# A change to a kernel

A Trainium2 kernel in Tile for eight cores. Each change is traced through the code before it is run; then its result is given, and at the end why.

## The inputs

From the reference program:

~~~python
kernel_name = 'mk_recurrent_d1_jaxref_r8_1aa4d4'
_drawn_inputs = setup_float32
def setup_float32(seed: int=0):
    np.random.seed(seed)
    _w = jnp.asarray
    def _L0_attn_setup():
        import jax, jax.numpy as jnp
        import numpy as np
        DIM = 128
        DIM_HEADS = 128
        HEADS = 8
        DHEAD = DIM_HEADS // HEADS
        EPS = 1e-06
        def _l2norm(t, axis=-1):
            n = jnp.sqrt(jnp.sum(t * t, axis=axis, keepdims=True))
            return t / jnp.maximum(n, 1e-12)
        key = jax.random.key(0)
        k1, k2, k3 = jax.random.split(key, 3)
        x = jax.random.normal(k1, (8, 512, DIM), dtype=jnp.float32)
        norm_weight = jnp.ones((DIM,), dtype=jnp.float32)
        w_qkv = jax.random.normal(k2, (3 * DIM_HEADS, DIM), dtype=jnp.float32) * (1.0 / np.sqrt(DIM))
        temperature = jnp.zeros((HEADS, 1, 1), dtype=jnp.float32)
        w_out = jax.random.normal(k3, (DIM, DIM_HEADS), dtype=jnp.float32) * (1.0 / np.sqrt(DIM_HEADS))
        return {'x': x, 'norm_weight': norm_weight, 'w_qkv': w_qkv, 'temperature': temperature, 'w_out': w_out}
    _L0_attn_in = _L0_attn_setup()
    def _L0_ffn_setup():
        import jax, jax.numpy as jnp
        import numpy as np
        B, S, D, E, F = (2, 256, 128, 8, 512)
        key = jax.random.key(0)
        ks = jax.random.split(key, 4)
        return {'hidden_states': jax.random.normal(ks[0], (B, S, D), dtype=jnp.float32), 'Wr': jax.random.normal(ks[1], (D, E), dtype=jnp.float32) * (1.0 / np.sqrt(D)), 'W1': jax.random.normal(ks[2], (E, D, F), dtype=jnp.float32) * (1.0 / np.sqrt(D)), 'b1': jnp.zeros((E, F), dtype=jnp.float32), 'W2': jax.random.normal(ks[3], (E, F, D), dtype=jnp.float32) * (1.0 / np.sqrt(F)), 'b2': jnp.zeros((E, D), dtype=jnp.float32)}
    _L0_ffn_in = _L0_ffn_setup()
    _d = {'L0_attn_x': _L0_attn_in['x'], 'L0_attn_norm_weight': _L0_attn_in['norm_weight'], 'L0_attn_w_qkv': _L0_attn_in['w_qkv'], 'L0_attn_temperature': _L0_attn_in['temperature'], 'L0_attn_w_out': _L0_attn_in['w_out'], 'L0_ffn_Wr': _L0_ffn_in['Wr'], 'L0_ffn_W1': _L0_ffn_in['W1'], 'L0_ffn_b1': _L0_ffn_in['b1'], 'L0_ffn_W2': _L0_ffn_in['W2'], 'L0_ffn_b2': _L0_ffn_in['b2']}
    _x0 = _d['L0_attn_x']
    _d['L0_attn_x'] = jax.random.normal(jax.random.fold_in(jax.random.key(0), 1), (2, 1024, 128), dtype=_x0.dtype)
    del _x0
    return _d
def setup_float32(seed=0):
    import zlib
    import numpy as np
    out = dict(_drawn_inputs(seed))
    spreads = {'L0_attn_norm_weight': (1.0, 0.6),
     'L0_attn_temperature': (0.0, 2.0),
     'L0_ffn_b1': (0.0, 0.8),
     'L0_ffn_b2': (0.0, 0.8)}
    factors = {}
    for name, (base, spread) in spreads.items():
        noise = np.random.default_rng([zlib.crc32(name.encode()), seed]).standard_normal(out[name].shape)
        drawn = base * np.exp(spread * noise) if base else spread * noise
        out[name] = jnp.asarray(drawn.astype(out[name].dtype))
    for name, factor in factors.items():
        out[name] = (out[name] * factor).astype(out[name].dtype)
    return out
def setup_inputs():
    return {k: jnp.asarray(v).astype(jnp.bfloat16) for k, v in setup_float32(0).items()}
~~~

## The kernel

This version passes the check below.

~~~python
from contextlib import ExitStack
import numpy as np
from concourse import bass, mybir
from concourse.libnrt import get_dma_mask_from_physical, logical_to_physical_core_id, PhysicalAddress
F32 = mybir.dt.float32
F16 = mybir.dt.float16
BF = mybir.dt.bfloat16
I32 = mybir.dt.int32
ACT = mybir.ActivationFunctionType
ALU = mybir.AluOpType
AX = mybir.AxisListType
ENG = mybir.EngineType
NE, FF, D, C = 8, 512, 128, 64
NS = NE * C
ROUNDS = 256 // C
FULL = int(np.float32(C).view(np.int32))
def input_shard_spec():
    return {"L0_attn_x": ("core_a", ("core_b", "hbm"), None)}
def kernel(tc, ins, outs):
    nc = tc.nc
    x, out = ins["L0_attn_x"], outs[0]
    wr, w1, w2 = ins["L0_ffn_Wr"], ins["L0_ffn_W1"], ins["L0_ffn_W2"]
    b1, b2 = ins["L0_ffn_b1"], ins["L0_ffn_b2"]
    wqkv, wout = ins["L0_attn_w_qkv"], ins["L0_attn_w_out"]
    nw, temp = ins["L0_attn_norm_weight"], ins["L0_attn_temperature"]
    V, S, G, T = nc.vector, nc.scalar, nc.gpsimd, nc.tensor
    with (
        tc.sbuf_pool(name="wk", bufs=1) as wk,
        tc.psum_pool(name="ps", bufs=8) as psp,
        tc.manual_schedule(engines={ENG.PE, ENG.Activation, ENG.DVE, ENG.Pool, ENG.SP}),
    ):
        def mm(o, l, r, **k):
            k.setdefault("start", True)
            k.setdefault("stop", True)
            T.matmul(o, lhsT=l, rhs=r, **k)
        def core(arm):
            first = arm.logical - arm.logical % 8
            return arm.logical % 8, lambda q: logical_to_physical_core_id(first + q, arm.node_id_4, trn_type="TRN2")
        def psum(shape, dt, name):
            return psp.tile(shape, dt, name=name, tag="ps")
        def sb(shape, dt, name):
            return wk.tile(shape, dt, name=name)
        x_sb = sb([128, 2, D], BF, "x_sb")
        wr_sb = sb([128, NE], BF, "wr_sb")
        wq_sb = sb([128, 3, D], BF, "wq_sb")
        wo_sb = sb([128, D], BF, "wo_sb")
        b1w = sb([128, FF], BF, "b1w")
        b2r = sb([128, D], BF, "b2r")
        nw_sb = sb([128, 1], BF, "nw_sb")
        tp_sb = sb([128, 1], BF, "tp_sb")
        w1_sb = [sb([128, 2, FF], BF, f"w1_{k}") for k in range(4)]
        w2_sb = [sb([128, 2, 4, D], BF, f"w2_{k}") for k in range(4)]
        def w1_load(k):
            nc.sync.dma_start(out=w1_sb[k][:], in_=w1[2 * k:2 * k + 2].rearrange("e d f -> d e f"))
        def w2_load(k, h=None):
            if h is None:
                nc.sync.dma_start(out=w2_sb[k][:], in_=w2[2 * k:2 * k + 2].rearrange("e (p c) d -> p e c d", c=4))
            else:
                nc.sync.dma_start(out=w2_sb[k][:, h], in_=w2[2 * k + h].rearrange("(p c) d -> p c d", c=4))
        nc.sync.dma_start(out=x_sb[:], in_=x.rearrange("o (p j) d -> p (o j) d", j=2))
        nc.sync.dma_start(out=wr_sb[:], in_=wr[:, :])
        nc.sync.dma_start(out=wq_sb[:], in_=wqkv.rearrange("(p t) c -> p t c", t=3))
        w1_load(0)
        w1_load(1)
        nc.sync.dma_start(out=b1w[64:72, :], in_=b1[:, :])
        nc.sync.dma_start(out=b1w[96:104, :], in_=b1[:, :])
        tv = temp[:, :, 0]
        nc.sync.dma_start(out=tp_sb[:], in_=bass.AP(tensor=tv.tensor, offset=tv.offset, ap=[[1, 8], [0, 16], [1, 1]]))
        w1_load(2)
        w1_load(3)
        w2_load(0)
        w2_load(1, 0)
        NP = 34
        gall = sb([128, 4, NP], F32, "gall")
        every = sb([128, 8, 2 * D], BF, "every")
        ident = sb([128, 128], BF, "ident")
        ones = sb([128, 128], BF, "ones")
        nones = sb([128, 128], BF, "nones")
        cm = sb([128, 128], BF, "cm")
        tri = sb([128, 128], BF, "tri")
        one = sb([1, 1], F32, "one")
        ee = sb([128, 1], F32, "ee")
        ev = sb([128, 2, 2], F32, "ev")
        base = sb([1, 2, NE], BF, "base")
        G.iota(base[:], pattern=[[0, 2], [-256, NE]], base=2048, channel_multiplier=0, allow_small_or_imprecise_dtypes=True)
        V.memset(one[:], 1.0)
        V.memset(ident[:], 1.0)
        G.affine_select(out=ident[:], in_=ident[:], compare_op=ALU.is_equal, fill=0.0, base=0,
                        pattern=[[-1, 128]], channel_multiplier=1)
        G.dma_start(out=nw_sb[:], in_=nw.rearrange("(p o) -> p o", o=1))
        for g in range(2):
            G.dma_start(out=b1w[32 * g:32 * g + 8, :], in_=b1[:, :])
        V.memset(tri[:], -1.0)
        V.memset(cm[:], 1.0 / 128.0)
        V.memset(ones[:], 1.0)
        V.memset(nones[:], -1.0)
        V.memset(ee[:], 2.718281828459045)
        V.memset(ev[:], -0.5)
        V.memset(every[:, 1:6, :], 0.0)
        far = sb([128, NP], F32, "far")
        V.memset(far[:], 0.0)
        warm = sb([1, 1], F32, "warm")
        S.activation(warm[:], one[:], ACT.Gelu)
        S.mul(b2r[:], ones[:], 0.0)
        S.mul(every[:, 6:8, :], ones[:, 0:1].broadcast_to([128, 512]).rearrange("p (r f) -> p r f", r=2), 0.0)
        G.affine_select(out=tri[:], in_=tri[:], compare_op=ALU.is_ge, fill=0.0, base=-1,
                        pattern=[[1, 128]], channel_multiplier=-1)
        eb8 = sb([128, 8, 1], F32, "eb8")
        eb = sb([128, 8, C], BF, "eb")
        V.reduce_sum(eb8[:, :, 0], ident[:].rearrange("p (g r) -> p r g", g=4)[:, 0:8, :], axis=AX.X)
        own = sb([128, 2, 1], F32, "own")
        V.reduce_sum(own[:, :, 0], ident[:].rearrange("p (a b j) -> p b a j", b=2, j=16), axis=AX.XY)
        V.tensor_scalar(far[:, 0:32].rearrange("p (b j) -> p b j", b=2), own[:].broadcast_to([128, 2, 16]), 1e14, -1e14,
                        ALU.mult, ALU.add)
        st = sb([128, 2, 6], F32, "st")
        mv = sb([128, 2, 2], F32, "mv")
        var = mv[:, :, 1]
        pp = psum([128, 2, NE], F32, "p_p")
        pxT = psum([128, 256], F32, "p_xT")
        pw = psum([128, NE], F32, "p_w")
        mm(pp[:], ones[0:1, :], base[:], stop=False)
        pk = psum([128, 512], F32, "p_keep")
        def keep(n):
            mm(pk[:, 0:n], ones[:], ones[:, 0:1].broadcast_to([128, n]))
        for n in (512, 512, 256, 128):
            keep(n)
        for j in range(2):
            mm(pxT[:, j * 128:(j + 1) * 128], x_sb[:, j, :], ident[:])
            V.bn_stats(st[:, j, :], x_sb[:, j, :])
        keep(256)
        mm(pw[:], cm[:], wr_sb[:])
        keep(256)
        keep(256)
        xT = sb([128, 256], BF, "xT")
        S.copy(xT[:], pxT[:])
        S.copy(eb[:], eb8[:].broadcast_to([128, 8, C]))
        nwf = sb([128, 1], F32, "nwf")
        S.copy(nwf[:], nw_sb[:])
        for j in range(2):
            V.bn_aggr(mv[:, j, :], st[:, j, :])
        vv = sb([128, 2, 2], F32, "vv")
        V.tensor_scalar(vv[:, 1, :], var, 1.0 + 1e-6, 1e-11, ALU.mult, ALU.add)
        wrc = sb([128, 2, NE], BF, "wrc")
        wrf = sb([128, NE], F32, "wrf")
        V.tensor_tensor(wrc[:, 0, :], wr_sb[:], pw[:], ALU.subtract)
        V.tensor_tensor(wrf[:], wr_sb[:], pw[:], ALU.subtract)
        r2 = sb([128, 2], F32, "r2")
        V.reciprocal(r2[:], vv[:, 1, :])
        V.tensor_tensor(wrc[:, 1, :], wrf[:], wrc[:, 0, :], ALU.subtract)
        rs = sb([128, 2, 2], F32, "rs")
        G.tensor_scalar(vv[:, 0, :], var, 1e-5, None, ALU.add)
        G.tensor_tensor(rs[:], vv[:], ev[:], ALU.pow)
        ion = sb([128, NE, C], F16, "ion")
        G.iota(ion[:], pattern=[[-256, NE], [-1, C]], base=2048, channel_multiplier=0, allow_small_or_imprecise_dtypes=True)
        exchanges = ExitStack()
        cc = exchanges.enter_context(tc.collective(replica_groups=[list(range(8))], shared_outs=[gall[:, 0:3, :], every[:]], sems=3))
        tpf = sb([128, 1], F32, "tpf")
        G.tensor_copy(tpf[:], tp_sb[:])
        et = sb([128, 1], F32, "et")
        G.tensor_tensor(et[:], ee[:], tpf[:], ALU.pow)
        xc = sb([128, 2, D], BF, "xc")
        xr = sb([128, 2, D], BF, "xr")
        for j in range(2):
            V.tensor_scalar(xc[:, j, :], x_sb[:, j, :], mv[:, j, 0:1], None, ALU.subtract)
        pwT = psum([128, 3, D], F32, "p_wT")
        for t in range(3):
            mm(pwT[:, t, :], wq_sb[:, t, :], ident[:])
        pl = psum([128, 2, NE], F32, "p_l")
        for j in range(2):
            for i in range(2):
                mm(pl[:, j, :], xT[:, j * 128:(j + 1) * 128], wrc[:, i, :], start=i == 0, stop=i == 1)
        keep(512)
        keep(128)
        mx = sb([128, 2, 1], F32, "mx")
        V.tensor_scalar(xr[:, 0, :], xc[:, 0, :], r2[:, 0:1], None, ALU.mult)
        V.reduce_max(mx[:, :, 0], pl[:], axis=AX.X)
        V.tensor_scalar(xr[:, 1, :], xc[:, 1, :], r2[:, 1:2], None, ALU.mult)
        pg = psum([128, 128], F32, "p_gram")
        for j in range(2):
            mm(pg[:], xc[:, j, :], xr[:, j, :], start=j == 0, stop=j == 1)
        wT = sb([128, 3 * D], BF, "wT")
        wTv = wT[:].rearrange("c (p t) -> c t p", t=3)
        S.mul(wTv[:, :, 0:86], pwT[:, :, 0:86], nwf[:])
        gram = sb([128, 128], BF, "gram")
        S.copy(gram[:], pg[:])
        mask = sb([128, 2, NE], BF, "mask")
        V.tensor_tensor(mask[:], pl[:], mx[:].broadcast_to([128, 2, NE]), ALU.is_equal)
        lc = sb([128, 2, NE], F32, "lc")
        S.copy(lc[:], pl[:])
        keep(96)
        mm(pp[:], tri[:], mask[:], start=False, stop=False)
        mm(pp[:, 1, :], nones[:], mask[:, 0, :], start=False)
        pct = psum([128, NE], F32, "p_ct")
        for j in range(2):
            mm(pct[:], ones[:], mask[:, j, :], start=j == 0, stop=j == 1)
        pxc = psum([128, 256], BF, "p_xcT")
        for j in range(2):
            T.transpose(pxc[:, j * 128:(j + 1) * 128], xc[:, j, :], ident[:])
        pt1 = [psum([128, 128], F32, f"p_t1{t}") for t in range(2)]
        for t in (1, 0):
            mm(pt1[t][:], gram[:], wT[:, t * D:(t + 1) * D])
        xcT = sb([128, 256], BF, "xcT")
        S.copy(xcT[:], pxc[:])
        xn = sb([128, 2, D], BF, "xn")
        for j in range(2):
            V.tensor_scalar(xn[:, j, :], xc[:, j, :], rs[:, 0, j:j + 1], None, ALU.mult)
        cd = sb([128, 2, NE], F32, "cd")
        code = sb([128, 2], F32, "code")
        for j in range(2):
            V.tensor_tensor_reduce(out=cd[:, j, :], in0=pp[:, j, :], in1=mask[:, j, :], scale=1.0, scalar=0.0,
                                   op0=ALU.mult, op1=ALU.max, accum_out=code[:, j:j + 1])
        flag = sb([1, 1], F32, "flag")
        V.reduce_max(flag[:], pct[0:1, :], axis=AX.X)
        phs = {}
        def banks(phs):
            for q in range(2):
                for g in range(4):
                    h, cp = g // 2, g % 2
                    r = slice(32 * g, 32 * g + 8)
                    mm(phs[h, cp][:, q, :], b1w[r, 2 * cp + q::4], eb[r, 4 * h:4 * h + 4, :], start=q == 0, stop=False)
        for h in range(2):
            for cp in range(2):
                phs[h, cp] = psum([128, 2, 256], F32, f"ph{h}{cp}")
        banks(phs)
        oh = sb([128, 2, NS], BF, "oh")
        ionf = ion[:].rearrange("p e c -> p (e c)")
        def one_hot(h, j):
            s = slice(h * 256, h * 256 + 256)
            V.tensor_scalar(oh[:, j, s], ionf[:, s], code[:, j:j + 1], None, ALU.is_equal)
        t1k = sb([128, 128], BF, "t1k")
        S.copy(t1k[:], pt1[1][:])
        S.mul(wTv[:, :, 86:128], pwT[:, :, 86:128], nwf[:])
        sq = sb([128, 2, D], BF, "sq")
        one_hot(0, 0)
        for t in range(2):
            V.tensor_tensor(sq[:, t, :], wT[:, t * D:(t + 1) * D], pt1[t][:], ALU.mult)
        S.copy(wo_sb[0:1, 0:1], sq[0:1, 1, 0:1])
        nc.sync.dma_start(out=wo_sb[:], in_=wout[:, :])
        nc.sync.dma_start(out=b2r[0:NE, :], in_=b2[:, :])
        w2_load(1, 1)
        w2_load(2)
        for h in range(2):
            w2_load(3, h)
        one_hot(0, 1)
        one_hot(1, 0)
        def gather(ps, o_, h, js=range(2)):
            for j in js:
                mm(ps[:], xn[:, j, :], o_[:, j, h * 256:(h + 1) * 256], start=j == 0, stop=j == 1)
        psel = [psum([128, 256], F32, f"p_sel{h}") for h in range(2)]
        pS = psum([128, NP], F32, "p_s")
        gather(psel[0], oh, 0, [0])
        for g in range(4):
            s = slice(32 * g, 32 * g + 32)
            mm(pS[s, 0:32], wT[:, s], t1k[:, s])
        for t in range(2):
            mm(pS[:, 32 + t:33 + t], sq[:, t, :], ones[:, 0:1])
        gather(psel[0], oh, 0, [1])
        pay = gall[:, 3, :]
        V.tensor_tensor(pay, pS[:], far[:], ALU.add)
        one_hot(1, 1)
        xs = sb([128, NS], BF, "xs")
        S.copy(xs[:, 0:256], psel[0][:])
        ly = sb([128, 2, NE], F32, "ly")
        for j in range(2):
            V.tensor_scalar(ly[:, j, :], lc[:, j, :], mx[:, j, :], rs[:, 0, j:j + 1], ALU.subtract, ALU.mult)
        th = sb([128, 2, NE], F32, "th")
        ht = sb([128, 2, 4, 256], BF, "ht")
        def up(ph, ht_, xs_, h, cp):
            for q in range(2):
                c = 2 * cp + q
                for e in range(4 * h, 4 * h + 4):
                    s = slice((e - 4 * h) * C, (e - 4 * h) * C + C)
                    mm(ph[:, q, s], w1_sb[e // 2][:, e % 2, c::4], xs_[:, e * C:e * C + C], start=False,
                       stop=q == 1 and e % 4 == 3)
            S.activation(ht_[:, h, 2 * cp:2 * cp + 2, :], ph[:], ACT.Gelu)
        gather(psel[1], oh, 1)
        S.copy(xs[:, 256:512], psel[1][:])
        pv = psum([128, 256], F32, "p_v")
        mm(pv[:], wT[:, 2 * D:3 * D], xcT[:])
        vT = sb([128, 256], BF, "vT")
        S.activation(th[:], ly[:], ACT.Tanh, scale=0.5)
        V.tensor_copy(vT[:], pv[:])
        dn = sb([128, 2, NE], F32, "dn")
        V.tensor_scalar(dn[:], th[:], -1.0, 1.0, ALU.mult, ALU.add)
        V.reciprocal(dn[:], dn[:])
        up(phs[0, 0], ht, xs, 0, 0)
        up(phs[0, 1], ht, xs, 0, 1)
        for arm in tc.SwitchCoreId([ENG.Pool], n=128):
            r, phys = core(arm)
            def near(d):
                return phys(r // 4 * 4 + (r + d) % 4)
            for d in range(1, 4):
                pa = PhysicalAddress.from_phys(near(d), node_id=arm.node_id_4)
                cc.remote_dma(gall[:, d - 1, :], pay, remote_sem=cc.sems[0], pid=pa.pnc, routing_id=pa.rid,
                              dma_engine_mask=get_dma_mask_from_physical(near(0), near(d)))
            n = sum(bin(get_dma_mask_from_physical(near(-d), near(0))).count("1") for d in range(1, 4))
            cc.wait_inc(cc.sems[0], n, acquire=[gall[:, 0:3, :]])
        accd = sb([128, 2, D], BF, "accd")
        G.memset(accd[:], 0.0)
        def transposed(po_, o_, q):
            for k in range(2):
                for j in range(2):
                    T.transpose(po_[:, k, j, :], o_[:, j, (2 * q + k) * 128:(2 * q + k + 1) * 128], ident[:])
        oht = sb([128, 4, 2, 128], BF, "oht")
        woT = sb([128, D], BF, "woT")
        poh = [psum([128, 2, 2, 128], BF, f"p_oh{q}") for q in range(2)]
        transposed(poh[0], oh, 0)
        pwo = psum([128, D], BF, "p_wo")
        T.transpose(pwo[:], wo_sb[:], ident[:])
        for cp in range(2):
            up(phs[1, cp], ht, xs, 1, cp)
        transposed(poh[1], oh, 1)
        val = nc.values_load(flag[0:1, 0:1].bitcast(I32), min_val=0,
                             max_val=2**31 - 1, skip_runtime_bounds_check_because="only compared with zero")
        ex = sb([128, 2, NE], F32, "ex")
        pm = sb([128, 2], F32, "pm")
        cf = sb([128, 2], F32, "cf")
        gs = sb([128, NP], F32, "gs")
        n2 = sb([128, 2], F32, "n2")
        rn = sb([128, 2], F32, "rn")
        V.reduce_sum(gs[:, 32:34], gall[:, :, 32:34].rearrange("p r f -> p f r"), axis=AX.X)
        V.tensor_scalar(n2[:], gs[:, 32:34], 1e-24, None, ALU.max)
        G.tensor_tensor(rn[:], n2[:], ev[:, 0, :], ALU.pow)
        V.reduce_sum(gs[:, 0:32], gall[:, :, 0:32].rearrange("p r f -> p f r"), axis=AX.X)
        V.tensor_scalar(gs[:, 0:32], gs[:, 0:32], et[:], 0.5, ALU.mult, ALU.mult)
        V.tensor_copy(oht[:, 0:2], poh[0][:])
        rk = sb([128, 32], F32, "rk")
        V.transpose(rk[:], rn[:, 1:2].broadcast_to([128, 32]))
        V.scalar_tensor_tensor(ex[:], th[:], 1.0, dn[:], ALU.add, ALU.mult)
        sim = sb([128, 32], F32, "sim")
        smx = sb([128, 1], F32, "smx")
        V.tensor_tensor_reduce(out=sim[:], in0=gs[:, 0:32], in1=rk[:], scale=rn[:, 0:1], scalar=-3e38, op0=ALU.mult,
                               op1=ALU.max, accum_out=smx[:])
        S.copy(woT[:], pwo[:])
        tt = sb([128, 32], F32, "tt")
        S.activation(tt[:], sim[:], ACT.Tanh, bias=smx[:], scale=-1.0)
        V.reduce_sum(pm[:], ex[:], axis=AX.X)
        V.tensor_copy(oht[:, 2:4], poh[1][:])
        dd = sb([128, 32], F32, "dd")
        V.tensor_scalar(dd[:], tt[:], 1.0, None, ALU.add)
        V.reciprocal(pm[:], pm[:])
        V.reciprocal(dd[:], dd[:])
        hp = sb([128, 2], F32, "hp")
        V.tensor_scalar(hp[:], pm[:], 0.5, None, ALU.mult)
        ex2 = sb([128, 32], F32, "ex2")
        sm = sb([128, 1], F32, "sm")
        V.scalar_tensor_tensor(ex2[:], tt[:], -1.0, dd[:], ALU.add, ALU.mult, accum_out=sm[:])
        V.tensor_tensor(cf[:], hp[:], rs[:, 1, :], ALU.mult)
        V.reciprocal(sm[:], sm[:])
        at = sb([128, 32], BF, "at")
        V.tensor_scalar(at[:], ex2[:], sm[:], None, ALU.mult)
        y = sb([128, 4, D], BF, "y")
        def down(po, ht_, k):
            for c in range(-1, 4):
                for h in range(2):
                    s = (2 * k + h) % 4 * C
                    if c < 0:
                        mm(po[h * 64:h * 64 + 64, :], eb[:, 2 * k + h, :], b2r[:], stop=False)
                    else:
                        mm(po[h * 64:h * 64 + 64, :], ht_[:, k // 2, c, s:s + C], w2_sb[k][:, h, c, :], start=False, stop=c == 3)
        po = []
        acc = []
        for k in range(4):
            po.append(psum([128, D], F32, f"po{k}"))
            down(po[k], ht, k)
            S.copy(y[:, k, :], po[k][:])
        acc = [psum([128, D], F32, f"acc{j}") for j in range(2)]
        for k in range(3):
            for j in range(2):
                mm(acc[j][:], oht[:, k, j, :], y[:, k, :], start=k == 0, stop=False)
        for j in range(2):
            mm(acc[j][:], oht[:, 3, j, :], y[:, 3, :], start=False)
        p1 = psum([128, 128], F32, "p_t1")
        for g in range(4):
            s = slice(32 * g, 32 * g + 32)
            mm(p1[s, :], at[s, :], woT[s, :])
        t1 = sb([128, 128], BF, "t1")
        V.tensor_copy(t1[:], p1[:])
        p3 = [psum([128, D], F32, f"p_so{j}") for j in range(2)]
        for j in range(2):
            mm(p3[j][:], vT[:, j * 128:(j + 1) * 128], t1[:])
        def finish(acc, p3, tz, az, g, o):
            for j in range(2):
                S.activation(tz[:, j, :], acc[j][:], ACT.Tanh, scale=hp[:, j:j + 1])
            S.mul(az[:], acc[1][:], cf[:, 1:2])
            V.scalar_tensor_tensor(tz[:, 0, :], tz[:, 0, :], 1.0, acc[0][:], ALU.add, ALU.mult)
            V.scalar_tensor_tensor(tz[:, 1, :], tz[:, 1, :], 1.0, az[:], ALU.add, ALU.mult)
            V.scalar_tensor_tensor(g[:, 0, :], p3[0][:], cf[:, 0:1], tz[:, 0, :], ALU.mult, ALU.mult)
            V.tensor_tensor(g[:, 1, :], p3[1][:], tz[:, 1, :], ALU.mult)
            for j in range(2):
                V.tensor_add(o[:, j, :], g[:, j, :], x_sb[:, j, :])
        def results(n):
            return (sb([128, 2, D], F32, f"tz{n}"), sb([128, D], F32, f"az{n}"), sb([128, 2, D], BF, f"g{n}"),
                    sb([128, 2, D], BF, f"o{n}"))
        res = results("")
        finish(acc, p3, *res)
        code_r = sb([128, 2], F32, "code_r")
        oh_r = sb([128, 2, NS], BF, "oh_r")
        xs_r = sb([128, NS], BF, "xs_r")
        ht_r = sb([128, 2, 4, 256], BF, "ht_r")
        oht_r = sb([128, 4, 2, 128], BF, "oht_r")
        y_r = sb([128, 4, D], BF, "y_r")
        with tc.If(val > FULL):
            V.tensor_copy(code_r[:], code[:])
            with tc.For_i(1, ROUNDS, 1):
                V.tensor_scalar(code_r[:], code_r[:], float(C), None, ALU.add)
                for j in range(2):
                    V.tensor_scalar(oh_r[:, j, :], ionf[:], code_r[:, j:j + 1], None, ALU.is_equal)
                for h in range(2):
                    pg = psum([128, 256], F32, f"p_g{h}_r")
                    gather(pg, oh_r, h)
                    V.tensor_copy(xs_r[:, h * 256:h * 256 + 256], pg[:])
                phr = {(h, cp): psum([128, 2, 256], F32, f"ph{h}{cp}_r") for h in range(2) for cp in range(2)}
                banks(phr)
                for h in range(2):
                    for cp in range(2):
                        up(phr[h, cp], ht_r, xs_r, h, cp)
                for q in range(2):
                    pr = psum([128, 2, 2, 128], BF, f"p_oh{q}_r")
                    transposed(pr, oh_r, q)
                    V.tensor_copy(oht_r[:, 2 * q:2 * q + 2], pr[:])
                for k in range(4):
                    pr = psum([128, D], F32, f"po{k}_r")
                    down(pr, ht_r, k)
                    S.copy(y_r[:, k, :], pr[:])
                for j in range(2):
                    pr = psum([128, D], F32, f"acc{j}_i")
                    for k in range(4):
                        mm(pr[:], oht_r[:, k, j, :], y_r[:, k, :], start=k == 0, stop=k == 3)
                    V.tensor_add(accd[:, j, :], accd[:, j, :], pr[:])
            acc_r = [psum([128, D], F32, f"acc{j}_r") for j in range(2)]
            p3_r = [psum([128, D], F32, f"p_so{j}_r") for j in range(2)]
            for j in range(2):
                mm(acc_r[j][:], ident[:], accd[:, j, :], stop=False)
                for k in range(4):
                    mm(acc_r[j][:], oht[:, k, j, :], y[:, k, :], start=False, stop=k == 3)
                mm(p3_r[j][:], vT[:, j * 128:(j + 1) * 128], t1[:])
            finish(acc_r, p3_r, *res)
        ov = out.rearrange("b t d -> (b t d)").rearrange("(r p f) -> p r f", r=8, p=128)
        def send(o):
            of = o[:].rearrange("p j d -> p (j d)")
            nc.sync.dma_start(out=ov[:, 0, :], in_=of)
            for arm in tc.SwitchCoreId([ENG.Pool], n=128):
                r, phys = core(arm)
                if r:
                    pa = PhysicalAddress.from_phys(phys(0), node_id=arm.node_id_4)
                    cc.remote_dma(every[:, r, :], of, remote_sem=cc.sems[1 + r // 4], pid=pa.pnc, routing_id=pa.rid,
                                  dma_engine_mask=get_dma_mask_from_physical(phys(r), phys(0)))
                else:
                    for half in range(2):
                        n = sum(bin(get_dma_mask_from_physical(phys(q), phys(0))).count("1")
                                for q in range(max(1, half * 4), half * 4 + 4))
                        cc.wait_inc(cc.sems[1 + half], n, acquire=[every[:, half * 4:half * 4 + 4, :]])
        send(res[3])
        exchanges.close()
        nc.sync.dma_start(out=ov[:, 1:4, :], in_=every[:, 1:4, :])
        nc.sync.dma_start(out=ov[:, 4:8, :], in_=every[:, 4:8, :])
~~~

## The check

Each version is built for the chip and then run in the instruction-level simulator with its race detector on. The run must end, and the outputs must be finite and agree with the reference within bounds. A version can fail by a data race, a semaphore race, a deadlock, NaN or inf, wrong values, a read of memory that it has not written, or a refusal by the build. The simulator fills memory that was never written with NaN and refuses most reads of bytes that still belong to an earlier tile. Tile gives a tile its slot at its first write; tiles of one tag take their slots in the order in which the code first writes them, while other ready work may be reordered; a deadlock over slots is found when the kernel is built. The race detector takes semaphore waits and drains, with what follows from them, as order. Queue order serves between TensorE's matmuls and transposes, except in the row-tile case below; on another engine it does not order a compute instruction's write after an earlier compute instruction's read, whatever the distance. It also counts as data races, when nothing orders them, two engines on one PSUM bank and 32-partition quadrant, reads included; two matmuls from different row tiles of one tiling mode into one bank and quadrant; and two Pool instructions in which different Q7 cores both read or both write the same 16 partitions, the cores being counted from each operand's start partition. A wait on an engine's compute instruction covers its earlier compute instructions. Most reads of SBUF or PSUM bytes last written under another tensor's name are refused, padding included.

## Change 1, to the kernel above

~~~diff
--- before.py
+++ after.py
@@ -62,14 +62,15 @@
         nc.sync.dma_start(out=wq_sb[:], in_=wqkv.rearrange("(p t) c -> p t c", t=3))
         w1_load(0)
         w1_load(1)
-        nc.sync.dma_start(out=b1w[64:72, :], in_=b1[:, :])
-        nc.sync.dma_start(out=b1w[96:104, :], in_=b1[:, :])
+        bv = b1[:, :]
+        nc.sync.dma_start(out=b1w[:].rearrange("(g r) f -> g r f", g=4)[:, 0:8, :],
+                          in_=bass.AP(tensor=bv.tensor, offset=bv.offset, ap=[[0, 4], [FF, 8], [1, FF]]))
         tv = temp[:, :, 0]
         nc.sync.dma_start(out=tp_sb[:], in_=bass.AP(tensor=tv.tensor, offset=tv.offset, ap=[[1, 8], [0, 16], [1, 1]]))
         w1_load(2)
         w1_load(3)
         w2_load(0)
-        w2_load(1, 0)
+        nc.sync.dma_start(out=wo_sb[:], in_=wout[:, :])
         NP = 34
         gall = sb([128, 4, NP], F32, "gall")
         every = sb([128, 8, 2 * D], BF, "every")
@@ -88,8 +89,6 @@
         G.affine_select(out=ident[:], in_=ident[:], compare_op=ALU.is_equal, fill=0.0, base=0,
                         pattern=[[-1, 128]], channel_multiplier=1)
         G.dma_start(out=nw_sb[:], in_=nw.rearrange("(p o) -> p o", o=1))
-        for g in range(2):
-            G.dma_start(out=b1w[32 * g:32 * g + 8, :], in_=b1[:, :])
         V.memset(tri[:], -1.0)
         V.memset(cm[:], 1.0 / 128.0)
         V.memset(ones[:], 1.0)
@@ -234,10 +233,9 @@
         one_hot(0, 0)
         for t in range(2):
             V.tensor_tensor(sq[:, t, :], wT[:, t * D:(t + 1) * D], pt1[t][:], ALU.mult)
-        S.copy(wo_sb[0:1, 0:1], sq[0:1, 1, 0:1])
-        nc.sync.dma_start(out=wo_sb[:], in_=wout[:, :])
+        S.copy(b2r[0:1, 0:1], sq[0:1, 0, 0:1])
         nc.sync.dma_start(out=b2r[0:NE, :], in_=b2[:, :])
-        w2_load(1, 1)
+        w2_load(1)
         w2_load(2)
         for h in range(2):
             w2_load(3, h)
@@ -246,12 +244,12 @@
         def gather(ps, o_, h, js=range(2)):
             for j in js:
                 mm(ps[:], xn[:, j, :], o_[:, j, h * 256:(h + 1) * 256], start=j == 0, stop=j == 1)
+        pS = psum([128, NP], F32, "p_s")
+        for g in range(4):
+            r = slice(32 * g, 32 * g + 32)
+            mm(pS[r, 0:32], wT[:, r], t1k[:, r])
         psel = [psum([128, 256], F32, f"p_sel{h}") for h in range(2)]
-        pS = psum([128, NP], F32, "p_s")
         gather(psel[0], oh, 0, [0])
-        for g in range(4):
-            s = slice(32 * g, 32 * g + 32)
-            mm(pS[s, 0:32], wT[:, s], t1k[:, s])
         for t in range(2):
             mm(pS[:, 32 + t:33 + t], sq[:, t, :], ones[:, 0:1])
         gather(psel[0], oh, 0, [1])
@@ -303,13 +301,13 @@
                     T.transpose(po_[:, k, j, :], o_[:, j, (2 * q + k) * 128:(2 * q + k + 1) * 128], ident[:])
         oht = sb([128, 4, 2, 128], BF, "oht")
         woT = sb([128, D], BF, "woT")
-        poh = [psum([128, 2, 2, 128], BF, f"p_oh{q}") for q in range(2)]
-        transposed(poh[0], oh, 0)
+        poh = psum([128, 4, 2, 128], BF, "p_oh")
+        for q in range(2):
+            transposed(poh[:, 2 * q:2 * q + 2], oh, q)
+        for cp in range(2):
+            up(phs[1, cp], ht, xs, 1, cp)
         pwo = psum([128, D], BF, "p_wo")
         T.transpose(pwo[:], wo_sb[:], ident[:])
-        for cp in range(2):
-            up(phs[1, cp], ht, xs, 1, cp)
-        transposed(poh[1], oh, 1)
         val = nc.values_load(flag[0:1, 0:1].bitcast(I32), min_val=0,
                              max_val=2**31 - 1, skip_runtime_bounds_check_because="only compared with zero")
         ex = sb([128, 2, NE], F32, "ex")
@@ -323,7 +321,7 @@
         G.tensor_tensor(rn[:], n2[:], ev[:, 0, :], ALU.pow)
         V.reduce_sum(gs[:, 0:32], gall[:, :, 0:32].rearrange("p r f -> p f r"), axis=AX.X)
         V.tensor_scalar(gs[:, 0:32], gs[:, 0:32], et[:], 0.5, ALU.mult, ALU.mult)
-        V.tensor_copy(oht[:, 0:2], poh[0][:])
+        V.tensor_copy(oht[:, 0:2], poh[:, 0:2])
         rk = sb([128, 32], F32, "rk")
         V.transpose(rk[:], rn[:, 1:2].broadcast_to([128, 32]))
         V.scalar_tensor_tensor(ex[:], th[:], 1.0, dn[:], ALU.add, ALU.mult)
@@ -334,19 +332,19 @@
         S.copy(woT[:], pwo[:])
         tt = sb([128, 32], F32, "tt")
         S.activation(tt[:], sim[:], ACT.Tanh, bias=smx[:], scale=-1.0)
-        V.reduce_sum(pm[:], ex[:], axis=AX.X)
-        V.tensor_copy(oht[:, 2:4], poh[1][:])
+        V.tensor_copy(oht[:, 2:4], poh[:, 2:4])
         dd = sb([128, 32], F32, "dd")
         V.tensor_scalar(dd[:], tt[:], 1.0, None, ALU.add)
+        V.reduce_sum(pm[:], ex[:], axis=AX.X)
+        V.reciprocal(dd[:], dd[:])
         V.reciprocal(pm[:], pm[:])
-        V.reciprocal(dd[:], dd[:])
         hp = sb([128, 2], F32, "hp")
-        V.tensor_scalar(hp[:], pm[:], 0.5, None, ALU.mult)
         ex2 = sb([128, 32], F32, "ex2")
         sm = sb([128, 1], F32, "sm")
         V.scalar_tensor_tensor(ex2[:], tt[:], -1.0, dd[:], ALU.add, ALU.mult, accum_out=sm[:])
+        V.tensor_scalar(hp[:], pm[:], 0.5, None, ALU.mult)
+        V.reciprocal(sm[:], sm[:])
         V.tensor_tensor(cf[:], hp[:], rs[:, 1, :], ALU.mult)
-        V.reciprocal(sm[:], sm[:])
         at = sb([128, 32], BF, "at")
         V.tensor_scalar(at[:], ex2[:], sm[:], None, ALU.mult)
         y = sb([128, 4, D], BF, "y")
~~~

### Trace

1. Hunks in order.
   - b1w: two SP loads (rows 64-71, 96-103) become one DMA. Its destination is `b1w[:].rearrange("(g r) f -> g r f", g=4)[:, 0:8, :]`, shape [4, 8, 512], and its source is [[0,4],[512,8],[1,512]].
   - SP: `w2_load(1, 0)` gives way to the full load of `wo_sb`.
   - Pool: the two loads of b1w rows 0-7 and 32-39 go.
   - ACT and SP: the one-element gate moves from `wo_sb` to `b2r`, and `w2_load(1)` is whole.
   - PE: the four `pS` quadrant matmuls come before `psel[0]`, with loop name `r` for `s`.
   - PE: two `p_oh` tiles become one [128, 4, 2, 128] BF tile, and `pwo` follows the last `up`.
   - DVE: the copies read slices of `poh`, and the `pm`, `dd`, `hp`, `cf` and `sm` operations are permuted.

2. Start with the gate on `b2r`. `S.mul(b2r[:], ones[:], 0.0)` writes all 128 rows. Then `S.copy(b2r[0:1, 0:1], sq[0:1, 0, 0:1])` writes one element, and the DMA writes rows 0-7. `sq[:, 0, :]` is written by the t=0 multiply, just above in program order. These are ordinary write dependencies on one named tile, tracked. The reader `down` then sees b2 in rows 0-7 and zeros below.

3. Is `wo_sb` written once and wholly before use? `nc.sync.dma_start(out=wo_sb[:], in_=wout[:, :])` is the only writer now, and `T.transpose(pwo[:], wo_sb[:], ident[:])` is its reader, behind the DMA's semaphore. `w2_load(1)` writes both halves of `w2_sb[1]`, which `down(po[1], ...)` reads. Complete.

4. PSUM slots, by first write: pp 1, pk 2, pxT 3, pw 4, pwT 5, pl 6, pg 7, pct 8, pxc 9, p_t11 10, p_t10 11, the four ph 12-15, pS 16, psel0 17, psel1 18, pv 19, poh 20, pwo 21, po 22-25, acc 26-27, p1 28, p3 29-30. Taking slots in rotation as a model:
   - pS follows pct, whose reader `V.reduce_max(flag...)` precedes the one_hots.
   - psel0 follows pxc, read by the xcT copy.
   - psel1 and pv follow the pt1 tiles, read by `t1k` and `sq`.
   - poh and pwo follow ph00 and ph01, freed by the first Gelus.
   - po0 and po1 follow ph10 and ph11, freed by the last Gelus, issued before `down`.
   - p1 follows poh, freed by the copy to `oht[:, 2:4]`.
   - p3 follows pwo and po0, freed by the `woT` and `y` copies.

   No slot waits on an instruction queued behind its own user. There is no cycle.

5. The `pS` order: `mm(pS[r, 0:32], wT[:, r], t1k[:, r])` has K=128, so one row tile and four column tiles. Every write uses start=True and nothing accumulates in this bank, so the bits cleared by the later column-32 and column-33 matmuls cost nothing. Does rebinding `r` disturb anything? `banks` has its own `r`, and `r, phys = core(arm)` rebinds it before `near` is called. It does not.

6. `poh` takes 4·2·128·2 = 2048 bytes, exactly one bank. `po_[:, k, j, :]` on the slice gives a [128, 128] output. Each transpose has an even count and an aligned start, so its pairs are whole words; the Trainium skill's PSUM page says such transposes never accumulate. Could `V.tensor_copy(oht[:, 0:2], poh[:, 0:2])` read while PE fills the other half? Both rounds of transposes stand earlier in program order, and the same-bank tracking of one tensor makes the copy wait for them. They need `one_hot(1, 1)`, far earlier on DVE. PE goes on to other banks.

7. DVE permutation: `reduce_sum(pm)` comes before `reciprocal(pm)`, then `hp`, then `cf`. `dd` is added, inverted, then used in `ex2` with `sm`. `reciprocal(sm)` follows, then `at`. Each value is written before its read and the arithmetic is unchanged.

8. Now the merged b1w load. The tile's row is FF = 512 elements, 1024 bytes. The destination in flat form is [[32·512, 4], [512, 8], [1, 512]]. Dim 0 moves 32 partitions, but dim 1, which is not leading, moves one whole partition. Can an SBUF-side DMA do that? The Trainium skill's DMA page states that such a pattern builds and runs but mis-addresses: the partition comes from dim 0 only, and later steps run inside that partition's row. Its exemption is a destination walked through a DGE shape register; nothing printed asks for one.

9. By hand, for g=0: r=0 puts 1024 bytes in partition 0 at b1w+0, as wanted. r=1 goes to partition 0 at b1w+1024, past the tile. A middle trip, r=4, goes to b1w+4096, and r=7 ends at b1w+8192. For g=3 the same happens in partition 96. So 7168 bytes past the tile are overwritten in partitions 0, 32, 64 and 96. If tiles lie in creation order, those bytes hold `b2r`, `nw_sb`, `tp_sb` and the first `w1` tiles, but the exact addresses are not printed.

10. Who else writes b1w rows 1-7, 33-39, 65-71 and 97-103? The old per-group loads did, each with one leading partition dim of 8. All four are gone and no memset covers b1w. Then `mm(phs[h, cp][:, q, :], b1w[r, 2 * cp + q::4], eb[...])` reads eight rows per group, seven of them unwritten and NaN-filled. The zeros in `eb` do not help, since 0·NaN is NaN.

11. The source repeats through step 0 with count 4, which is legal because a source may repeat. It lies in DRAM, where any dim may step. Only the destination is at fault.

12. Ranking. Under the stated DMA addressing, the out-of-tile write and the unwritten b1w rows come on every schedule. The stray bytes may also race with the w1 loads, which depends on unseen placement. If the pattern were taken flat, all 32 rows would be right and no other step would stop the kernel. The forecast is an out-of-bounds access and a read of unwritten b1w rows in `banks`, with a race over the neighbouring tiles as the next candidate.

Verdict before the run: it reads memory that it has not written, or goes out of bounds (chance of passing: 32 in 100).

### Result

The version read memory that it had not written, or went out of bounds.

~~~text
concourse.bass_interp.WorkerFailure: Worker process crashed during simulation: 1 (exit code 1), 2 (exit code 1), 3 (exit code 1), 4 (exit code 1), 5 (exit code 1), 6 (exit code 1), 7 (exit code 1), 8 (exit code 1)
Worker 1 raised ValueError: b1w_106: access pattern [[16384, 4], [1, 4096]] at element offset 0, with 2-byte elements, spans bytes [0, 8192) of each partition, counted from the tensor's first byte there, but the tensor's bytes there are [0, 1024). On trn2 a run past the end does not wrap into the next partition: it lands on whatever is allocated after the tensor in the same one. Keep the access inside the tensor, or allocate one tensor that covers the whole range
(The other workers' errors are in this exception's `raised`, and on stderr.)
~~~

## Trying a fix

Steps 8 and 9 found it: on `b1w` the message's `[[16384, 4], [1, 4096]]` is the four groups and eight merged 512-element rows, 8192 bytes against 1024. A repair can give each group's eight rows a leading partition dimension; four SP loads do so.

~~~diff
--- before.py
+++ after.py
@@ -63,7 +63,6 @@
         w1_load(0)
         w1_load(1)
-        bv = b1[:, :]
-        nc.sync.dma_start(out=b1w[:].rearrange("(g r) f -> g r f", g=4)[:, 0:8, :],
-                          in_=bass.AP(tensor=bv.tensor, offset=bv.offset, ap=[[0, 4], [FF, 8], [1, FF]]))
+        for g in range(4):
+            nc.sync.dma_start(out=b1w[32 * g:32 * g + 8, :], in_=b1[:, :])
         tv = temp[:, :, 0]
         nc.sync.dma_start(out=tp_sb[:], in_=bass.AP(tensor=tv.tensor, offset=tv.offset, ap=[[1, 8], [0, 16], [1, 1]]))
~~~

Each destination now starts at partition 32g, steps one row in its only partition dimension and stays within 1024 bytes, so every row that `banks` reads is written. Two more SP loads are issued, and no space is added. The crash came before the moved `wo_sb` load, the `b2r` gate and the one-bank `poh` could be judged; their dependencies look complete, so a hidden second fault is the smaller risk. Chance of passing: 88 in 100.

The patched version passed the check.

The run confirms that four loads with eight leading partitions each build, stay inside `b1w` and give right values; it was not made on a chip. The patch cures the fault. It gives up the single merged load but keeps the Pool queue free of these loads. "Two more SP loads" counts only the loads of `b1w`, against the first kernel; against the failing version there are three more. Over all SP loads the patched version has one more than the first kernel, 19 against 18, because `w2_load(1)` is now one load for two. Moving two of the four back to Pool would also mend it. No run tested the other hunks alone.

## Why change 1 failed

Only dim 0 of an SBUF-side DMA pattern selects partitions; later dims run along one partition. The rule is in the Trainium skill's page on DMA, which reports, as measured on trn2, that such a pattern builds, runs and puts the data in unrelated SBUF bytes, so the outputs on a chip would be wrong too. That page exempts only a destination walked through a DGE shape register, and nothing here asks for one. Before the change, two SP loads and two Pool loads each took their eight rows through dim 0.

The trace in hindsight. The forecast was right. Steps 8 and 9 decided it, and both hold.

The result settles the doubt left in step 12, whether the pattern might be taken flat: it is not. Step 9's list of neighbouring tiles rests on a placement that is not printed and stays unsettled. Step 10's read of unwritten rows follows from the arithmetic but was not run, since the access was refused first; the patched version does not have it. That version keeps the shared `poh` bank and the reordered vector operations of steps 6 and 7, and passed in the simulator.

To carry over. When several DMAs into row blocks of an SBUF tile are merged into one, write out the SBUF side's [step, count] pairs: if any dim after the first steps a whole row, those rows land along one partition, unless the pattern is a destination walked through a DGE shape register, so compare the run's bytes with the tile's bytes per partition.
